# Neighbour aggregation of the attention loop: paired-row PE sums over a full PSUM bank, with the softmax denominator moved to VectorE

A Trainium2 kernel in raw Bass, reviewed for correctness before it was run.

## The reference

~~~python
import numpy as np
import jax
import jax.numpy as jnp
def _softmax(x, axis=-1):
    return jax.nn.softmax(x, axis=axis)
def _gelu(x):
    return jax.nn.gelu(x, approximate=True)
def _silu(x):
    return jax.nn.silu(x)
def _sigmoid(x):
    return jax.nn.sigmoid(x)
def _layernorm(x, axis=-1, eps=1e-05):
    m = jnp.mean(x, axis=axis, keepdims=True)
    v = jnp.var(x, axis=axis, keepdims=True)
    return (x - m) / jnp.sqrt(v + eps)
def _scatter_add(tgt, idx, src, axis=0):
    return tgt.at[idx].add(src)
def _segment_sum(src, seg, n):
    return jax.ops.segment_sum(src, seg, n)
kernel_name = 'mk_gps_d1_gnn_r8_630044'
def setup_inputs(seed: int=0):
    np.random.seed(seed)
    _w = jnp.asarray
    def _rec_inputs():
        import jax
        import jax.numpy as jnp
        _gk = jax.random.key(seed)
        x = -0.003407 + 1.001 * jax.random.normal(jax.random.fold_in(_gk, 1), (6250, 256), jnp.float32)
        _s = jax.random.randint(jax.random.fold_in(_gk, 2), (100000,), 0, 6250, jnp.int32)
        _d = jax.random.randint(jax.random.fold_in(_gk, 3), (100000,), 0, 6250, jnp.int32)
        _loop = jnp.arange(6250, dtype=jnp.int32)
        src = jnp.concatenate([_s, _d, _loop])
        dst = jnp.concatenate([_d, _s, _loop])
        _o = jnp.argsort(dst, stable=True)
        src = src[_o]
        dst = dst[_o]
        edge_weight1 = jax.random.uniform(jax.random.fold_in(_gk, 12), (206250, 1), jnp.float32, 0.0, 1)
        return (x, src, dst, edge_weight1)
    x, src, dst, edge_weight1 = _rec_inputs()
    def _L0_gnn_setup():
        import jax, jax.numpy as jnp
        import numpy as np
        BS = 512
        EMBED = 256
        NHEAD = 8
        HDIM = EMBED // NHEAD
        E = BS * BS
        def _xavier(key, shape):
            lim = float(np.sqrt(6.0 / (shape[0] + shape[1])))
            return jax.random.uniform(key, shape, jnp.float32, -lim, lim)
        key = jax.random.key(seed)
        ks = jax.random.split(key, 6)
        feats = jax.random.normal(ks[0], (BS, EMBED), jnp.float32)
        dst = jnp.repeat(jnp.arange(BS), BS)
        src = jnp.tile(jnp.arange(BS), BS)
        edge_index = jnp.stack([src, dst], axis=1).astype(jnp.int32)
        edge_attr = jnp.zeros((E, 1), jnp.float32)
        return {'feats': feats, 'edge_index': edge_index, 'edge_attr': edge_attr, 'Wq': _xavier(ks[1], (EMBED, EMBED)), 'bq': jnp.zeros((EMBED,), jnp.float32), 'Wk': _xavier(ks[2], (EMBED, EMBED)), 'bk': jnp.zeros((EMBED,), jnp.float32), 'Wv': _xavier(ks[3], (EMBED, EMBED)), 'bv': jnp.zeros((EMBED,), jnp.float32), 'Wo': _xavier(ks[4], (EMBED, EMBED)), 'bo': jnp.zeros((EMBED,), jnp.float32)}
    _L0_gnn_all = _L0_gnn_setup()
    _L0_gnn_in = {k: v for k, v in _L0_gnn_all.items() if k in ('Wq', 'bq', 'Wk', 'bk', 'Wv', 'bv', 'Wo', 'bo')}
    del _L0_gnn_all
    def _L0_mix_setup():
        import jax, jax.numpy as jnp
        import numpy as np
        HEADS, DIM_HEAD = (8, 64)
        EPS = 1e-05
        def instance_norm(t):
            mu = jnp.mean(t, axis=-1, keepdims=True)
            var = jnp.mean((t - mu) ** 2, axis=-1, keepdims=True)
            return (t - mu) * jax.lax.rsqrt(var + EPS)
        key = jax.random.key(seed)
        k1, k2, k3, k4 = jax.random.split(key, 4)
        B, N, D = (8, 1024, 256)
        inner = HEADS * DIM_HEAD
        x = jax.random.normal(k1, (B, N, D), jnp.float32)
        w_qkv = jax.random.normal(k2, (3 * inner, D), jnp.float32) / np.sqrt(D).astype(np.float32)
        w_out = jax.random.normal(k3, (D, inner), jnp.float32) / np.sqrt(inner).astype(np.float32)
        b_out = 0.01 * jax.random.normal(k4, (D,), jnp.float32)
        return {'x': x, 'w_qkv': w_qkv, 'w_out': w_out, 'b_out': b_out}
    _L0_mix_all = _L0_mix_setup()
    _L0_mix_in = {k: v for k, v in _L0_mix_all.items() if k in ('w_qkv', 'w_out', 'b_out')}
    del _L0_mix_all
    def _L0_ffn_setup():
        import math
        import jax, jax.numpy as jnp
        import numpy as np
        CAPACITY_FACTOR = 1.25
        key = jax.random.key(seed)
        ks = jax.random.split(key, 5)
        B, L, D, F, E = (8, 1024, 256, 1024, 8)
        h = jax.random.normal(ks[0], (B, L, D), dtype=jnp.float32)
        gate_w = jax.random.normal(ks[1], (D, E), dtype=jnp.float32) * 0.02
        gate_b = jnp.zeros((E,), dtype=jnp.float32)
        w1 = jax.random.normal(ks[2], (E, D, F), dtype=jnp.float32) * (1.0 / math.sqrt(D))
        b1 = jnp.zeros((E, F), dtype=jnp.float32)
        w2 = jax.random.normal(ks[3], (E, F, D), dtype=jnp.float32) * (1.0 / math.sqrt(F))
        b2 = jnp.zeros((E, D), dtype=jnp.float32)
        return {'h': h, 'gate_w': gate_w, 'gate_b': gate_b, 'w1': w1, 'b1': b1, 'w2': w2, 'b2': b2}
    _L0_ffn_all = _L0_ffn_setup()
    _L0_ffn_in = {k: v for k, v in _L0_ffn_all.items() if k in ('gate_w', 'gate_b', 'w1', 'b1', 'w2', 'b2')}
    del _L0_ffn_all
    return {'x': x, 'src': src, 'dst': dst, 'edge_weight1': edge_weight1, 'L0_gnn_Wq': _L0_gnn_in['Wq'], 'L0_gnn_bq': _L0_gnn_in['bq'], 'L0_gnn_Wk': _L0_gnn_in['Wk'], 'L0_gnn_bk': _L0_gnn_in['bk'], 'L0_gnn_Wv': _L0_gnn_in['Wv'], 'L0_gnn_bv': _L0_gnn_in['bv'], 'L0_gnn_Wo': _L0_gnn_in['Wo'], 'L0_gnn_bo': _L0_gnn_in['bo'], 'L0_mix_w_qkv': _L0_mix_in['w_qkv'], 'L0_mix_w_out': _L0_mix_in['w_out'], 'L0_mix_b_out': _L0_mix_in['b_out'], 'L0_ffn_gate_w': _L0_ffn_in['gate_w'], 'L0_ffn_gate_b': _L0_ffn_in['gate_b'], 'L0_ffn_w1': _L0_ffn_in['w1'], 'L0_ffn_b1': _L0_ffn_in['b1'], 'L0_ffn_w2': _L0_ffn_in['w2'], 'L0_ffn_b2': _L0_ffn_in['b2']}
def reference(x, src, dst, edge_weight1, L0_gnn_Wq, L0_gnn_bq, L0_gnn_Wk, L0_gnn_bk, L0_gnn_Wv, L0_gnn_bv, L0_gnn_Wo, L0_gnn_bo, L0_mix_w_qkv, L0_mix_w_out, L0_mix_b_out, L0_ffn_gate_w, L0_ffn_gate_b, L0_ffn_w1, L0_ffn_b1, L0_ffn_w2, L0_ffn_b2):
    import jax
    import jax.numpy as jnp
    def _L0_gnn_ref(feats, edge_index, edge_attr, Wq, bq, Wk, bk, Wv, bv, Wo, bo):
        import jax, jax.numpy as jnp
        import numpy as np
        BS = 512
        EMBED = 256
        NHEAD = 8
        HDIM = EMBED // NHEAD
        E = BS * BS
        def _xavier(key, shape):
            lim = float(np.sqrt(6.0 / (shape[0] + shape[1])))
            return jax.random.uniform(key, shape, jnp.float32, -lim, lim)
        bs = feats.shape[0]
        scale = 1.0 / np.sqrt(HDIM)
        q = (feats @ Wq.T + bq).reshape(bs, NHEAD, HDIM).transpose(1, 0, 2)
        k = (feats @ Wk.T + bk).reshape(bs, NHEAD, HDIM).transpose(1, 0, 2)
        v = (feats @ Wv.T + bv).reshape(bs, NHEAD, HDIM).transpose(1, 0, 2)
        r, c = (edge_index[:, 0], edge_index[:, 1])
        qe = q[:, c, :]
        ke = k[:, r, :]
        ve = v[:, r, :]
        sim = jnp.einsum('hed,hed->eh', qe, ke) * scale
        m = jax.ops.segment_max(sim, c, num_segments=bs)
        p = jnp.exp(sim - m[c])
        s = jax.ops.segment_sum(p, c, num_segments=bs)
        attn = p / s[c]
        out_e = attn.T[..., None] * ve
        out_e = out_e.transpose(1, 0, 2).reshape(-1, NHEAD * HDIM)
        agg = jax.ops.segment_sum(out_e, c, num_segments=bs)
        return agg @ Wo.T + bo
    def _L0_mix_ref(x, w_qkv, w_out, b_out):
        import jax, jax.numpy as jnp
        import numpy as np
        HEADS, DIM_HEAD = (8, 64)
        EPS = 1e-05
        def instance_norm(t):
            mu = jnp.mean(t, axis=-1, keepdims=True)
            var = jnp.mean((t - mu) ** 2, axis=-1, keepdims=True)
            return (t - mu) * jax.lax.rsqrt(var + EPS)
        B, N, _ = x.shape
        H, Dh = (HEADS, DIM_HEAD)
        qkv = jnp.einsum('bnd,ed->bne', x, w_qkv)
        q, k, v = jnp.split(qkv, 3, axis=-1)
        def to_heads(t):
            return t.reshape(B, N, H, Dh).transpose(0, 2, 1, 3)
        q, k, v = (to_heads(q), to_heads(k), to_heads(v))
        k = instance_norm(k)
        v = instance_norm(v)
        dots = jnp.einsum('bhnd,bhne->bhde', k, v)
        out = jnp.einsum('bhnd,bhde->bhne', q, dots) / N
        out = out.transpose(0, 2, 1, 3).reshape(B, N, H * Dh)
        return jnp.einsum('bne,de->bnd', out, w_out) + b_out
    def _L0_ffn_ref(h, gate_w, gate_b, w1, b1, w2, b2):
        import math
        import jax, jax.numpy as jnp
        import numpy as np
        CAPACITY_FACTOR = 1.25
        B, L, D = h.shape
        E = gate_w.shape[1]
        T = B * L
        C = max(1, math.ceil(CAPACITY_FACTOR * T / E))
        x = h.reshape(T, D)
        logits = x @ gate_w + gate_b
        probs = jax.nn.softmax(logits, axis=-1)
        idx = jnp.argmax(probs, axis=-1)
        prb = jnp.take_along_axis(probs, idx[:, None], axis=1)[:, 0]
        one_hot = jax.nn.one_hot(idx, E, dtype=jnp.float32)
        pos = (jnp.cumsum(one_hot, axis=0) * one_hot).sum(-1).astype(jnp.int32) - 1
        kept = pos < C
        pos_safe = jnp.where(kept, pos, C)
        buf = jnp.zeros((E, C, D), dtype=h.dtype).at[idx, pos_safe].set(x, mode='drop')
        hmid = jax.nn.relu(jnp.einsum('ecd,edf->ecf', buf, w1) + b1[:, None, :])
        ybuf = jnp.einsum('ecf,efd->ecd', hmid, w2) + b2[:, None, :]
        pos_g = jnp.minimum(pos, C - 1)
        y_tok = ybuf[idx, pos_g] * (prb * kept)[:, None]
        y = y_tok.reshape(B, L, D)
        y = jnp.nan_to_num(y, nan=0.0, posinf=10000.0, neginf=-10000.0)
        return y
    edge_index_t = jnp.stack([src, dst], axis=1)
    xn = _layernorm(x, axis=-1)
    x = x + _L0_gnn_ref(xn, edge_index_t, edge_weight1, L0_gnn_Wq, L0_gnn_bq, L0_gnn_Wk, L0_gnn_bk, L0_gnn_Wv, L0_gnn_bv, L0_gnn_Wo, L0_gnn_bo) + _L0_mix_ref(xn[None], L0_mix_w_qkv, L0_mix_w_out, L0_mix_b_out)[0]
    x = x + _L0_ffn_ref(_layernorm(x, axis=-1)[None], L0_ffn_gate_w, L0_ffn_gate_b, L0_ffn_w1, L0_ffn_b1, L0_ffn_w2, L0_ffn_b2)[0]
    return x
_drawn_inputs = setup_inputs
def setup_inputs(seed=0):
    import zlib
    import numpy as np
    out = dict(_drawn_inputs(seed))
    spreads = {'L0_gnn_bq': (0.0, 0.271),
     'L0_gnn_bk': (0.0, 0.8),
     'L0_gnn_bv': (0.0, 0.1),
     'L0_gnn_bo': (0.0, 0.1),
     'L0_ffn_gate_b': (0.0, 0.1),
     'L0_ffn_b1': (0.0, 0.7),
     'L0_ffn_b2': (0.0, 0.498)}
    factors = {'L0_mix_b_out': 4.685}
    for name, (base, spread) in spreads.items():
        noise = np.random.default_rng([zlib.crc32(name.encode()), seed]).standard_normal(out[name].shape)
        drawn = base * np.exp(spread * noise) if base else spread * noise
        out[name] = jnp.asarray(drawn.astype(out[name].dtype))
    for name, factor in factors.items():
        out[name] = (out[name] * factor).astype(out[name].dtype)
    return out
~~~

## The kernel before

This version passed the check below.

Parts that the change does not touch are left out, as marked.

~~~python
import concourse.bass as bass
from concourse import mybir
from contextlib import ExitStack
N = 6250
NT = 49
NP = NT * 128
E = 206250
NB = 1612
NBP = 1664
EP = NBP * 128
D = 256
H = 8
C = 977
CP = 1024
CE = 978
J = 8
RING = 6
ROW = 520
BLK = 64
MB = 72
TW = 5
HR = 258
XW = 514
BATCHES = ((0, 2), (2, 4), (4, 5), (5, 6), (6, 7))
MIX = 16
AUX = 8
CH = 300
QI = 320
WIDE = 50 * QI + 4 * J * ROW
WAIT_ROWS = 21
PER_TILE = 3
PUMP = 2
EPS = 1e-5
BIG = 1e30
# ... lines 35 to 54 left out
def gps_layer_kernel(nc, x, src, dst, wall, ball, wmix, wqm, wout, wo, bo, b_out, gate_w, gate_b, w1, b1, w2, b2, out):
# ... lines 56 to 61 left out
    ALU = mybir.AluOpType
    ACT = mybir.ActivationFunctionType
    AX = mybir.AxisListType
    V, S, T, G, Y = nc.vector, nc.scalar, nc.tensor, nc.gpsimd, nc.sync
    ctx = ExitStack()
    with ctx:
        sems = {}
        def sem(name):
            sems[name] = Sem(ctx.enter_context(nc.semaphore(name)))
            return sems[name]
        A = ctx.enter_context(nc.sbuf_tensor("arena", [128, 53008 - WIDE], f32))
        with nc.sbuf_tensor("lead0", [128, 11776], f32) as _, nc.sbuf_tensor("row_halves", [128, 1024], f32r) as HX, \
                nc.sbuf_tensor("lead1", [128, 3200], f32) as _, nc.sbuf_tensor("front_halves", [128, 4352], f32r) as HF, \
                nc.sbuf_tensor("lead2", [128, 9792], f32) as _, nc.sbuf_tensor("rear_halves", [128, 2496], f32r) as HB:
            pass
        with nc.sbuf_tensor("halves", [128, WIDE], f32r) as HL:
            pass
        R12 = ctx.enter_context(nc.sbuf_tensor("wide", [128, WIDE], f32))
# ... lines 80 to 86 left out
        def dram(name, shape, dt=f32):
            return nc.dram_tensor(name, shape, dt, kind="Internal").ap()
        ps = [ctx.enter_context(nc.psum_tensor(f"ps{i}", [128, 512], f32)) for i in range(8)]
        kv_d = dram("kv_d", [NP, ROW])
        q_d = dram("q_d", [NP, QI])
        dst_d = dram("dst_d", [NBP, 128], i32)
# ... lines 93 to 96 left out
        hb_d = dram("hb_d", [H * CP, HR])
        sv, sa, sp, sg = sem("sv"), sem("sa"), sem("sp"), sem("sg")
        wait = Waits()
        def v(ins):
            return sv.inc(ins)
        def a(ins):
            return sa.inc(ins)
        def g(ins):
            return sg.inc(ins)
        def dma(eng, o, i, s, **kw):
            return s.inc(eng.dma_start(o, i, **kw), 16)
        def product(o, pairs, first=True, last=True):
            for i, (l, r) in enumerate(pairs):
                m = T.matmul(o, l, r, start=(first and i == 0), stop=(last and i == len(pairs) - 1))
            return m
        R0 = take(12544)
        R1 = R12[:, 0:50 * QI]
        R2 = R12[:, 50 * QI:WIDE]
        R3 = take(3848 + TW * (CH + 2) // 2)
        IDX = R12[:, WIDE - 3200:WIDE]
        xnT = R0.rearrange("p (t k n) -> p t k n", k=2, n=128)
        some = A[:, top[0]:top[0] + 264]
        finite = A[:, top[0]:top[0] + 512]
        ident, tri, ones = take(128), take(128), take(128)
        iota = take(128)
        wo_s = r3(take(512), 256)
        M_flat = take(512)
        M = r3(M_flat, 256)
        gbias = take(8)
        gw = r3(take(16), 8)
        e0 = take(1)
        epsc = take(1)
        nodeid = take(50)
        degS, rpS = take(50), take(50)
        rowsT = take(152).bitcast(i16)
        pidx, big49 = take(1), take(1)
        permS = take(50).bitcast(i32)
        slotS = take(50).bitcast(i32)
        tokid = take(50).bitcast(i32)
        valid = take(1)
        offi = take(1).bitcast(i32)
        offf = take(1)
        ixb = [take(J).bitcast(i32) for _ in range(RING)]
        alpha = [take(8) for _ in range(RING)]
        permc = take(1).bitcast(i32)
        S_sb = take(8 * (J + 2))
        means = [take(256) for _ in range(2)]
        ixs = take(1).bitcast(i32)
        nsl = take(64).bitcast(i32)
        acc = take(264)
        peak = take(8)
        Db = take(72)
        rin = take(8)
        pre = [512]
        def temp(n):
            pre[0] += n
            assert pre[0] <= 2048
            return R3[:, pre[0] - n:pre[0]]
        trib = temp(64).bitcast(bf16)
        e1 = temp(1)
        onesb = temp(64).bitcast(bf16)
        vals = r3(temp(NT * 3), 3)
        rank = temp(50).bitcast(i32)
        start_ = temp(50)
        sml = [temp(64) for _ in range(3)]
        S.preload_act_table_set("natural_log_exp_and_others")
        t_c = g(G.memset(ident, 0.0))
        t_c1 = g(G.memset(tri, 1.0))
        t_c2 = g(G.memset(ones, 1.0))
        wait(G, t_c2)
        t_id = g(G.affine_select(out=ident, in_=ident, compare_op=ALU.not_equal, fill=1.0, base=0,
                                 pattern=[[-1, 128]], channel_multiplier=1))
        t_tri = g(G.affine_select(out=tri, in_=tri, compare_op=ALU.is_gt, fill=0.0, base=0,
                                  pattern=[[1, 128]], channel_multiplier=-1))
        io_i = sml[0].bitcast(i32)
        t_io = g(G.iota(R3[:, 0:128].bitcast(i32), pattern=[[1, 128]], base=0, channel_multiplier=0))
        t_nd = g(G.iota(io_i[:, 0:50], pattern=[[1, 50]], base=0, channel_multiplier=NT))
        g(G.iota(tokid, pattern=[[128, 50]], base=0, channel_multiplier=1))
# ... lines 175 to 201 left out
        W = r3(R2[:, 0:1536], 768)
# ... lines 203 to 287 left out
        t = v(V.scalar_tensor_tensor(out=lo, in0=hi, scalar=-float(NT), in1=firsts, op0=ALU.mult, op1=ALU.add))
        v(V.tensor_tensor(oneH, iota.unsqueeze(1).to_broadcast([128, NB13, 128]), hi.unsqueeze(2).to_broadcast([128, NB13, 128]), ALU.is_equal))
        wait(V, t)
        t = v(V.tensor_tensor(oneL, iota[:, 0:NT].unsqueeze(1).to_broadcast([128, NB13, NT]),
                              lo.unsqueeze(2).to_broadcast([128, NB13, NT]), ALU.is_equal))
        wait(T, t)
        for i in range(NB13):
# ... lines 295 to 323 left out
        QUARTERS = [(0, 13), (13, 26), (26, 39), (39, 50)]
# ... lines 325 to 354 left out
        def ranks():
# ... lines 356 to 363 left out
            for c0, c1 in QUARTERS:
                t = v(V.tensor_tensor(less[:, c0:c1, :], rows[:, c0:c1, :],
                                      nodeid[:, c0:c1].unsqueeze(2).to_broadcast([128, c1 - c0, 128]), ALU.is_lt))
                yield
                wait(V, t)
                t = v(V.tensor_reduce(fine[:, c0:c1], less[:, c0:c1, :], AX.X, ALU.add))
                yield
            wait(V, t)
# ... lines 372 to 385 left out
            for c0, c1 in QUARTERS:
                c1 = min(c1, NT)
                t = v(V.tensor_tensor(OHc[:, c0:c1, :], iota.unsqueeze(1).to_broadcast([128, c1 - c0, 128]),
                                      fine[:, c0:c1].unsqueeze(2).to_broadcast([128, c1 - c0, 128]), ALU.is_equal))
                yield
            wait(T, t, t_tn)
# ... lines 392 to 416 left out
            for q in range(14):
                if q < 13:
                    b = ps[5 + 2 * (q % 2)]
                    wait(T, read.get(q - 2))
                    for i in range(min(4, NT - 4 * q)):
                        c = 4 * q + i
                        T.matmul(b[:, i * 128:(i + 1) * 128], start_[:, c:c + 1].to_broadcast([128, 128]), ident, start=True, stop=False)
                        m = T.matmul(b[:, i * 128:(i + 1) * 128], trib, OHc[:, c, :], start=False, stop=True)
                    made[q] = sp.inc(m)
# ... lines 426 to 494 left out
        def tables(t_tb, digit):
# ... lines 496 to 514 left out
            wait(T, t_ds)
            t = sp.inc(T.transpose(ps[5][0:50, 0:128], degS, ident))
            yield
            yield
            wait(V, t)
            mxd = sml[2]
            mtmp = sml[0]
            t = v(V.tensor_reduce(mxd[0:50, 0:1], ps[5][0:50, 0:128], AX.X, ALU.max))
            wait(V, t)
            t = v(V.tensor_scalar(out=mxd[0:50, 1:2], in0=mxd[0:50, 0:1], scalar1=float(J - 1), scalar2=float(J), op0=ALU.add, op1=ALU.max))
# ... lines 525 to 534 left out
            wait(T, t)
            T.matmul(ps[5][0:1, 128:178], mxd[0:50, 4:5], ident[0:50, 0:50], start=True, stop=True)
            t = sp.inc(T.matmul(ps[5][0:50, 192:193], tri[0:50, 0:50], mxd[0:50, 5:6], start=True, stop=True))
            t_i = v(V.tensor_copy(nth[:, 0:128], iota))
# ... lines 539 to 565 left out
            v(V.tensor_copy(nsl[0:1, 0:NT], mtmp[0:1, 0:NT]))
            v(V.tensor_reduce(mtmp[0:1, 50:51], few, AX.X, ALU.add))
            yield
            yield
# ... lines 570 to 614 left out
            t_nch = v(V.tensor_tensor(maskT[:, :, :, 0:J],
                                      r3(iota[:, 0:BLK], J).unsqueeze(1).to_broadcast([128, NT + 1, BLK // J, J]),
                                      degS.unsqueeze(2).unsqueeze(3).to_broadcast([128, NT + 1, BLK // J, J]), ALU.is_ge))
            wait(V, (sv, sv.n))
            t_nch = v(V.memset(maskT[:, :, 0, J], 1.0))
# ... lines 620 to 644 left out
        def mix_mean():
            wait(V, t_w2)
            t = v(V.tensor_reduce(mean, wmx.rearrange("p k (g d) -> p (k g) d", d=64), AX.X, ALU.add))
            wait(V, t)
            return v(V.tensor_scalar(out=mean, in0=mean, scalar1=1.0 / 64, scalar2=None, op0=ALU.mult))
# ... lines 650 to 656 left out
        for grp in range(7):
            for j in range(7):
# ... lines 659 to 674 left out
                for k in range(2):
                    t_tp[t] = sp.inc(T.transpose(pt[:, k * 128:(k + 1) * 128], xbuf[grp % 3][:, j, k * 128:(k + 1) * 128], ident))
                wait(S, t_tp[t])
                t_xT[t] = a(S.activation(xnT[:, t, :, :], r3(pt[:, 0:256], 128), ACT.Copy))
# ... lines 679 to 691 left out
                for u in tiles:
# ... lines 693 to 703 left out
                    wait(Y, t_bias[u])
                    dma(Y, kv_d[u * 128:(u + 1) * 128, :], stage[u % 3][:, 0:ROW], s_st[u % 3])
                    t_st[u % 3] = dma(Y, q_d[u * 128:(u + 1) * 128, 0:256], stage[u % 3][:, ROW:ROW + 256], s_st[u % 3])
                    if 16 <= u < 32:
                        i = u - 16
# ... lines 709 to 730 left out
        t_wm = v(V.tensor_tensor(W0.rearrange("p k (g d) -> p (k g) d", d=64), wmx.rearrange("p k (g d) -> p (k g) d", d=64),
                                 mean.unsqueeze(2).to_broadcast([128, 32, 64]), ALU.subtract))
        e_fr = sem("e_fr").h
        def grant(n, *tokens):
# ... lines 735 to 737 left out
        grant(RING - 1, t_bias[NT - 1], *t_st, (s_xn, s_xn.n), t_wm)
        kvb = [b.rearrange("p (j n) -> p j n", n=ROW) for b in
               [z[:, i * J * ROW:(i + 1) * J * ROW] for z, i in ((R2, 0), (R0, 0), (R0, 1), (R2, 2), (R2, 3), (R2, 1))]]
        kvv = [b[:, :, 256:ROW].rearrange("p j (h e) -> p j h e", e=33) for b in kvb]
        prod = R3[:, 0:2048]
        slow, kvs, q_row, o_row = prod[:, 0:256], prod[:, 256:256 + ROW], prod[:, 776:776 + QI], prod[:, 1096:1352]
        sp_ = R0[:, 12416:12512]
        mo = [R0[:, 11392:11648], *means]
        aT = r3(R0[:, 11648:11904], 128)
        acc3 = acc.rearrange("p (h e) -> p h e", e=33)
        psE = [ps[0], ps[1], ps[5]]
        xm = [R0[:, 8320 + 512 * i:8576 + 512 * i] for i in range(RING)]
        xr = [R0[:, 8576 + 512 * i:8832 + 512 * i] for i in range(RING)]
        brow = R0[0:1, 11904:12416]
        xw_ = [r3(b, 128) for b in (R0[:, 10368:10624], R0[:, 10624:10880], R1[:, NT * QI:NT * QI + 256])]
        raw = R0[:, 10880:11392]
        wq_s, wou_s = r3(R0[:, 8320:9344], 256), r3(R0[:, 9344:10368], 256)
        T1 = R0[:, 10368:11392]
        dsb = R0[:, 11904:12416]
        kv_sb = [M_flat, dsb]
        k_ps, v_ps = ps[4][:, 0:256], ps[4][:, 256:512]
        ssq, rr_, eps64 = st[:, 0:8], st[:, 8:16], st[:, 16:17]
        xm3 = [r3(b, 128) for b in xm]
        S_ps = S_sb
        S3 = S_ps.rearrange("p (j h) -> p j h", h=8)
        p_ps = ps[3][:, 0:8 * J]
        p3 = p_ps.rearrange("p (j h) -> p j h", h=8)
        D3 = Db.rearrange("p (j h) -> p j h", h=8)
        q_ps = ps[2][:, 0:256]
        qsf = R1
        ixf = R1.bitcast(i32)
        mkf = R3[:, 2048:2048 + (NT + 1) * MB // 2].bitcast(bf16)
        base_ps = [ps[4][:, 0:256], ps[7][:, 0:256]]
        def esem(n):
            return sem("e_" + n).h
        e_arr = [esem(f"arr{i}") for i in range(RING)]
        e_d, e_e, e_pv, e_sc, e_al, e_dm = [esem(n) for n in ("d", "e", "pv", "sc", "al", "dm")]
        e_prod, e_red, e_mask, e_max, e_n0, e_n1, e_n2, e_n3 = [esem(n) for n in
            ("prod", "red", "mask", "max", "n0", "n1", "n2", "n3")]
        e_fin, e_tp, e_at, e_wo, e_ao = [esem(n) for n in ("fin", "tp", "at", "wo", "ao")]
        e_x, e_bs = [[esem(f"{n}{i}") for i in range(RING)] for n in ("x", "bs")]
        e_xs, e_ix, e_i0, e_go, e_q = [esem(n) for n in ("xs", "ix", "i0", "go", "q")]
        e_bp, e_bc, e_br = [esem(n) for n in ("bp", "bc", "br")]
        e_kv, e_ke, e_k1, e_k2, e_k3, e_ks, e_kz, e_dz, e_wm = [esem(n) for n in
            ("kv", "ke", "k1", "k2", "k3", "ks", "kz", "dz", "wm")]
        e_xw = [esem(f"xw{i}") for i in range(3)]
        s_ag = sem("s_ag")
        e_so, e_si, e_sa, e_sd, e_se, e_sl, e_sg = [esem(n) for n in ("so", "si", "sa", "sd", "se", "sl", "sg")]
        l_fin, l_tp, l_at, l_wo, l_ao, l_sc = [esem(n) for n in ("lfin", "ltp", "lat", "lwo", "lao", "lsc")]
        loop = ExitStack()
        block = loop.enter_context(nc.Block())
        def regs(e, pre, names, init):
            out_ = []
            for n, i in zip(names, init):
                r = e.alloc_register(pre + n)
                e.reg_mov(r, i)
                out_.append(r)
            return out_
        def val(e, r, hi=1 << 24):
            return e.snap(r, min_val=0, max_val=hi)
        UNITS = 2 * NT
        def aligned(e, kind, end, hint=False):
            return nc.Fori(0, end, engines=(kind,))
        def rounds(e, pre, body, step, between, aux=AUX, kind=None):
            def turns(end, hint=False):
                return aligned(e, kind, end, hint) if kind is not None else e.Fori(0, end)
            (cnt_,) = regs(e, pre, ["cnt"], [1])
            e.reg_load(cnt_, nsl[0:1, 62:63])
            e.reg_add(cnt_, cnt_, -(MIX + 2 + AUX))
            with turns(MIX, True):
                for k in range(RING):
                    body(k, mix=True, i=k)
            for i in range(2 * RING):
                body(i % RING, join=step, i=i)
            between[0]()
            with turns(aux):
                for k in range(RING):
                    body(k, aux=True)
            between[1]()
            with turns(val(e, cnt_)):
                for k in range(RING):
# ... lines 819 to 883 left out
        def _(e):
            g_, freed, n_, ns, tl, ld, so, w2 = regs(
                e, "g_", ["g", "freed", "n", "ns", "tl", "ld", "so", "w2"], [0, 1, 0, 0, 0, 0, 0, 0])
            e.wait_ge(sv.h, t_rg[0][1])
            e.wait_ge(e_ix, RING)
            e.nop().then_inc(e_go, 1)
            def body(k):
# ... lines 891 to 897 left out
                def fetch(j):
                    e.indirect_dma_start(out=kvb[k][:, j, :], out_offset=None, in_=kv_d,
                                         in_offset=bass.IndirectOffsetOnAxis(ap=ixb[k][:, j:j + 1], axis=0)).then_inc(e_arr[k], 16)
                with e.If_eq(n_, J):
# ... lines 902 to 907 left out
            def late_row():
                e.reg_add(so, so, 1)
                e.reg_add(w2, w2, 16)
                e.wait_ge(e_so, so)
                e.nop().then_inc(e_dm, 1)
                e.indirect_dma_start(out=ixs, out_offset=None, in_=src_d, in_offset=bass.IndirectOffsetOnAxis(ap=offi, axis=1)
                                     ).then_inc(e_si, 16)
                e.wait_ge(e_si, w2)
                e.nop().then_inc(e_dm, 1)
                e.indirect_dma_start(out=kvs, out_offset=None, in_=kv_d, in_offset=bass.IndirectOffsetOnAxis(ap=ixs, axis=0)
                                     ).then_inc(e_sa, 16)
            def late_tile():
                e.reg_add(so, so, 1)
                e.reg_add(ld, ld, 1)
                e.wait_ge(e_so, so)
                e.nop().then_inc(e_dm, 1)
                e.indirect_dma_start(out=q_row, out_offset=None, in_=q_d, in_offset=bass.IndirectOffsetOnAxis(ap=permc, axis=0)
                                     ).then_inc(e_sg, 16)
                late_rows(e, ns, late_row)
                e.wait_ge(s_ag.h, 16 * NT)
# ... lines 928 to 943 left out
        def _(e):
            g_, gn, ns, tl, ld, sd, f_, qa, ix_, o_at, tp, u, bc, bd = regs(
                e, "a_", ["g", "gn", "ns", "tl", "ld", "sd", "f", "qa", "ix", "o_at", "tp", "u", "bc", "bd"],
                [0, 1, 0, 0, 0, 0, 0, 0, 0, 0, 0, 0, 0, 1])
            e.nop().then_inc(e_ao, 1)
# ... lines 949 to 1021 left out
            def body(k, mix=False, join=None, aux=False, i=0):
                record()
                e.wait_ge(e_prod, gn)
                query()
                e.activation(p_ps, Db[:, 0:8 * J], ACT.Exp)
                e.activation(alpha[k], D3[:, J, :], ACT.Exp).then_inc(e_e, 1)
                indices((k + 1) % RING)
                if mix:
# ... lines 1030 to 1047 left out
            def late_row():
                e.reg_add(sd, sd, 1)
                e.wait_ge(e_sd, sd)
                e.activation(sp_[:, 32:48], sp_[:, 16:32], ACT.Exp).then_inc(e_se, 1)
            def late_tile():
                e.reg_add(ld, ld, 1)
# ... lines 1054 to 1060 left out
        def _(e):
            cg, f_, tp, bp, xw, mw, ns, tl, ld = regs(
                e, "t_", ["g", "f", "tp", "bp", "xw", "mw", "ns", "tl", "ld"], [0, 0, 0, 0, 0, 16, 0, 0, 0])
            e.wait_ge(sv.h, sv.n)
            for i in (1, 2, 0):
                m = e.matmul(psE[i][:, 0:264], ident, some, start=True, stop=True)
            m.then_inc(e_fr, 1)
            def base_of(k):
                o = base_ps[k % 2]
                e.matmul(o, ident, xr[k], start=True, stop=False)
                for i in range(2):
                    e.matmul(o, xm3[k][:, i, :], M[:, i, :], start=False, stop=False)
# ... lines 1073 to 1085 left out
            e.wait_ge(e_dz, 1)
            e.matmul(ps[7][:, :], ident, dsb, start=True, stop=False)
            e.wait_ge(e_xw[0], 16)
            keys_values(0, 0)
            def mix_step(i):
                e.wait_ge(e_ks, cg)
                dots((i + 1) % 2)
                t = (i + 1) // 2
                if i % 2 == 1:
                    e.wait_ge(e_xw[t % 3], mw)
                e.wait_ge(e_ke, cg)
                keys_values(t % 3, (i + 1) % 2)
            def join(i):
# ... lines 1099 to 1118 left out
                                         start=(h == 0), stop=(h == 3))
                    m.then_inc(e_kv, 1)
            def first_base():
                e.wait_ge(e_ke, UNITS + 3)
                e.wait_ge(e_br, 32)
                e.wait_ge(e_xs, 48)
                base_of(RING - 1)
            def turn(k):
                e.reg_add(tp, tp, 1)
                e.wait_ge(e_fin, tp)
                e.nop().then_inc(e_dm, 1)
                e.wait_ge(e_ao, tp)
                e.transpose(ps[6][:, 0:128], mo[k % 3][:, 0:128], ident)
                e.transpose(ps[6][:, 128:256], mo[k % 3][:, 128:256], ident).then_inc(e_tp, 1)
            def project():
                e.wait_ge(e_at, tp)
                e.matmul(ps[6][:, 256:512], aT[:, 0, :], wo_s[:, 0, :], start=True, stop=False)
                e.matmul(ps[6][:, 256:512], aT[:, 1, :], wo_s[:, 1, :], start=False, stop=True).then_inc(e_wo, 1)
            def record():
                e.reg_add(cg, cg, 1)
                e.load([f_], tabF[:, bass.ds(val(e, cg, CH - 14) * TW + 2, 1)])
            def body(k, mix=False, join=None, aux=False, i=0):
                b = (k - 1) % RING
                record()
                if mix and i == RING - 1:
                    e.reg_add(mw, mw, 16)
                if aux:
                    e.reg_add(bp, bp, 1)
                    if k == 0:
                        e.reg_add(xw, xw, 32)
                with e.If_eq(f_, 1):
                    turn(k)
                e.wait_ge(e_pv, cg)
                for j in range(J):
                    m = e.matmul(psE[(k + 1) % 3][:, 0:264], ident, kvb[b][:, j, 256:ROW], start=(j == 0), stop=(j == J - 1))
                m.then_inc(e_fr, 1)
                if mix:
                    mix_step(i)
                if join is not None:
                    join(i)
                with e.If_eq(f_, 1):
                    project()
                if aux:
                    e.wait_ge(e_x[k], xw)
                    e.wait_ge(e_bc, bp)
                    base_of(k)
            rounds(e, "t_", body, join, (first_base, lambda: None))
            for k in range(2):
                record()
                with e.If_eq(f_, 1):
                    turn(k)
                    project()
            def late_tile():
                e.reg_add(ld, ld, 1)
                e.wait_ge(e_ao, NT + 1)
                e.nop().then_inc(e_dm, 1)
                e.wait_ge(l_fin, ld)
                e.transpose(ps[6][:, 0:128], mo[0][:, 0:128], ident)
                e.transpose(ps[6][:, 128:256], mo[0][:, 128:256], ident).then_inc(l_tp, 1)
                e.wait_ge(l_at, ld)
                e.matmul(ps[6][:, 256:512], aT[:, 0, :], wo_s[:, 0, :], start=True, stop=False)
                e.matmul(ps[6][:, 256:512], aT[:, 1, :], wo_s[:, 1, :], start=False, stop=True).then_inc(l_wo, 1)
            late_tiles(e, ns, tl, late_tile)
        @block.vector
        def _(e):
            cg, cn, c6, arr, p, f_, tf, ns, tl, ld, so, sa_, sg_, sl, se = regs(
                e, "v_", ["g", "cn", "c6", "arr", "p", "f", "tf", "ns", "tl", "ld", "so", "sa", "sg", "sl", "se"],
                [0, 1, RING - 3, 16 * J, 0, 0, 0, 0, 0, 0, 0, 0, 0, 0, 0])
            e.wait_ge(sv.h, sv.n)
            e.wait_ge(s_q.h, s_q.n)
            e.wait_ge(s_q0.h, s_q0.n)
            e.memset(acc, 0.0)
            for b in (S_ps, p_ps, *alpha):
                i = e.memset(b, 0.0)
            i.then_inc(e_n0, 1)
            e.wait_ge(e_n0, 1)
            e.wait_ge(e_fr, RING)
            e.memset(dsb, 0.0).then_inc(e_dz, 1)
            e.memset(kvb[RING - 1][:, :, 256:ROW], 0.0).then_inc(sv.h, 1)
            e.wait_ge(sv.h, sv.n + 1)
            e.memset(S3[:, J, :], -BIG)
            e.memset(S3[:, J + 1, :], -0.1 * BIG).then_inc(e_n0, 1)
            e.wait_ge(e_n0, 2)
            e.wait_ge(e_q, 1)
            def link(ins):
                e.reg_add(sl, sl, 1)
                ins.then_inc(e_sl, 1)
                e.wait_ge(e_sl, sl)
            def divide(out_, done):
                e.tensor_scalar(out=rin, in0=acc3[:, :, 32], scalar1=1e-30, scalar2=None, op0=ALU.max).then_inc(e_n2, 1)
                e.wait_ge(e_n2, tf)
                e.reciprocal(rin, rin).then_inc(e_n3, 1)
                e.wait_ge(e_n3, tf)
                e.tensor_tensor(out_.rearrange("p (h d) -> p h d", d=32), acc3[:, :, 0:32],
                                rin.unsqueeze(2).to_broadcast([128, 8, 32]), ALU.mult).then_inc(done, 1)
            def scores(k, count, arrived):
                e.wait_ge(e_arr[k], arrived)
                e.tensor_tensor(prod.rearrange("p (j n) -> p j n", n=256), kvb[k][:, :, 0:256],
                                q_ps.unsqueeze(1).to_broadcast([128, J, 256]), ALU.mult).then_inc(e_prod, 1)
                e.wait_ge(e_prod, count)
                e.tensor_reduce(S_ps[:, 0:8 * J], prod.rearrange("p (n d) -> p n d", d=32), AX.X, ALU.add).then_inc(e_red, 1)
            scores(0, 1, 16 * J)
            def record(k):
                e.reg_add(cg, cg, 1)
                e.reg_add(c6, c6, 1)
                e.load([arr, p, f_], tabF[:, bass.ds(val(e, cg, CH - 14) * TW, 3)])
            def total(k):
                e.wait_ge(e_fr, c6)
                e.tensor_tensor(acc, acc, psE[(k + 1) % 3][:, 0:264], ALU.add).then_inc(e_sc, 1)
            def tile_end(k):
                with e.If_eq(f_, 1):
                    e.reg_add(tf, tf, 1)
                    e.wait_ge(e_sc, cg)
                    divide(mo[k % 3], e_fin)
            def fade(k):
                e.wait_ge(e_sc, cg)
                e.tensor_tensor(acc3, acc3, alpha[(k + 3) % RING].unsqueeze(2).to_broadcast([128, 8, 33]), ALU.mult).then_inc(e_al, 1)
            def body(k):
                b = (k - 1) % RING
                record(k)
                e.reg_add(cn, cn, 1)
                m_now = mkf[:, bass.ds(val(e, p, (NT + 1) * MB - J - 1), J + 1)]
                total(k)
                tile_end(k)
                e.wait_ge(e_e, cg)
                e.tensor_tensor(kvv[b], kvv[b], p3.unsqueeze(3).to_broadcast([128, J, 8, 33]), ALU.mult).then_inc(e_pv, 1)
                e.wait_ge(e_red, cg)
                e.tensor_tensor(S3[:, 0:J + 1, :], S3[:, 0:J + 1, :], m_now.unsqueeze(2).to_broadcast([128, J + 1, 8]), ALU.add
                                ).then_inc(e_mask, 1)
                e.wait_ge(e_mask, cg)
                e.tensor_reduce(peak, S_ps.rearrange("p (j h) -> p h j", h=8), AX.X, ALU.max).then_inc(e_max, 1)
                e.wait_ge(e_max, cg)
                e.tensor_tensor(D3, S3[:, 0:J + 1, :], peak.unsqueeze(1).to_broadcast([128, J + 1, 8]), ALU.subtract).then_inc(e_d, 1)
                e.wait_ge(e_d, cg)
                e.tensor_copy(S3[:, J, :], peak)
                fade(k)
                scores((k + 1) % RING, cn, arr)
            (cnt_,) = regs(e, "v_", ["cnt"], [1])
            e.reg_load(cnt_, nsl[0:1, 62:63])
            with aligned(e, mybir.EngineType.DVE, val(e, cnt_), hint=False):
                for k in range(RING):
                    body(k)
            for k in range(2):
                record(k)
                total(k)
                tile_end(k)
                link(e.memset(sp_[:, 64:65], 0.0))
                fade(k)
                e.wait_ge(e_al, cg)
                e.nop().then_inc(e_dm, 1)
            def late_row():
                e.reg_add(so, so, 1)
                e.reg_add(se, se, 1)
                e.reg_add(sa_, sa_, 16)
                e.tensor_scalar(out=sp_[:, 64:65], in0=sp_[:, 65:66], scalar1=0.0, scalar2=-BIG, op0=ALU.is_le, op1=ALU.mult)
                link(e.tensor_copy(offi, offf))
                e.nop().then_inc(e_so, 1)
                e.wait_ge(e_sa, sa_)
                link(e.tensor_tensor(slow, kvs[:, 0:256], q_row[:, 0:256], ALU.mult))
                link(e.tensor_reduce(sp_[:, 0:8], slow.rearrange("p (h d) -> p h d", d=32), AX.X, ALU.add))
                link(e.tensor_scalar(out=sp_[:, 0:8], in0=sp_[:, 0:8], scalar1=sp_[:, 64:65], scalar2=None, op0=ALU.add))
                link(e.tensor_tensor(sp_[:, 8:16], sp_[:, 0:8], peak, ALU.max))
                e.tensor_tensor(sp_[:, 16:24], sp_[:, 0:8], sp_[:, 8:16], ALU.subtract)
                link(e.tensor_tensor(sp_[:, 24:32], peak, sp_[:, 8:16], ALU.subtract))
                e.tensor_copy(peak, sp_[:, 8:16]).then_inc(e_sd, 1)
                e.wait_ge(e_se, se)
                link(e.tensor_tensor(acc3, acc3, sp_[:, 40:48].unsqueeze(2).to_broadcast([128, 8, 33]), ALU.mult))
                link(e.tensor_tensor(slow.rearrange("p (h d) -> p h d", d=32),
                                     kvs[:, 256:ROW].rearrange("p (h e) -> p h e", e=33)[:, :, 0:32],
                                     sp_[:, 32:40].unsqueeze(2).to_broadcast([128, 8, 32]), ALU.mult))
                e.tensor_tensor(acc3[:, :, 0:32], acc3[:, :, 0:32], slow.rearrange("p (h d) -> p h d", d=32), ALU.add)
                e.tensor_tensor(acc3[:, :, 32], acc3[:, :, 32], sp_[:, 32:40], ALU.add)
                e.tensor_scalar(out=offf, in0=offf, scalar1=1.0, scalar2=float(E), op0=ALU.add, op1=ALU.min)
                link(e.tensor_scalar(out=sp_[:, 65:66], in0=sp_[:, 65:66], scalar1=-1.0, scalar2=None, op0=ALU.add))
                e.nop().then_inc(e_dm, 1)
            def late_tile():
                e.reg_add(ld, ld, 1)
                e.reg_add(tf, tf, 1)
                e.reg_add(sg_, sg_, 16)
                e.reg_add(so, so, 1)
                e.wait_ge(e_tp, NT)
                e.tensor_copy(permc, permS[:, bass.ds(val(e, tl, NT), 1)])
                e.tensor_copy(offf, rpS[:, bass.ds(val(e, tl, NT), 1)])
                e.tensor_copy(sp_[:, 65:66], degS[:, bass.ds(val(e, tl, NT), 1)])
                e.memset(peak, -0.1 * BIG)
                link(e.memset(acc, 0.0))
                e.nop().then_inc(e_so, 1)
                e.wait_ge(e_sg, sg_)
                e.nop().then_inc(e_dm, 1)
                late_rows(e, ns, late_row)
# ... lines 1309 to 1318 left out
        XH = R12[:, 0:NT * XW].rearrange("p (t w) -> p t w", w=XW)
# ... lines 1320 to 1352 left out
        def turn_h(u):
            pt = ps[4 + u % 3]
            wait(T, t_h[u], t_hT.get(u - 3))
            for k in range(2):
                m = T.transpose(pt[:, k * 128:(k + 1) * 128], XH[:, u, 256 + k * 128:256 + (k + 1) * 128], ident)
            t_ = sp.inc(m)
            wait(S, t_, t_lg.get(u - 3))
# ... lines 1360 to 1365 left out
        def logits(grp):
            wait(V, t_lg[grp * 7 + 6])
            t_ld[grp] = v(V.tensor_tensor(e3(L)[:, grp * 7:grp * 7 + 7, :], e3(gate_ps[grp % 2][:, 0:56]),
                                          gbias.unsqueeze(1).to_broadcast([128, 7, 8]), ALU.add))
        def route(g0, g1):
            c0, c1 = 7 * g0, 7 * g1
            n = c1 - c0
            l, ex, q_ = [e3(z)[:, c0:c1, :] for z in (L, Ex, q1)]
            col = lambda z: z[:, c0:c1]
            bc = lambda z: z[:, c0:c1].unsqueeze(2).to_broadcast([128, n, 8])
            rowe = lambda r: r.unsqueeze(1).to_broadcast([128, n, 8])
            oh = ohs[:, 0:8 * (n + 1)].rearrange("p (e c) -> p e c", e=8)
            pr = pre_[:, 0:8 * (n + 1)].rearrange("p (e c) -> p e c", e=8)
            rs_ = reset[:, 0:8 * (n + 1)].rearrange("p (e c) -> p e c", e=8)
            ce = lambda z: z.rearrange("p e c -> p c e")
            wait(V, t_ld[g1 - 1])
            seq(V.tensor_reduce(col(mx), l, AX.X, ALU.max))
            t = v(V.tensor_tensor(l, l, bc(mx), ALU.subtract))
            wait(S, t)
# ... lines 1385 to 1390 left out
            wait(V, t)
            seq(V.tensor_reduce(col(sm), ex, AX.X, ALU.add))
            seq(V.reciprocal(col(sm), col(sm)))
            yield
            seq(V.tensor_tensor(ex, ex, bc(sm), ALU.mult))
            seq(V.tensor_reduce(col(pm), ex, AX.X, ALU.max))
            v(V.tensor_copy(XH[:, c0:c1, 513], col(pm)))
            seq(V.tensor_tensor(q_, ex, bc(pm), ALU.is_equal))
            seq(V.tensor_tensor(q_, q_, rowe(rev), ALU.mult))
            seq(V.tensor_reduce(col(wv), q_, AX.X, ALU.max))
            seq(V.tensor_tensor(ce(oh[:, :, 1:n + 1]), bc(wv), rowe(rev), ALU.is_equal))
            if c1 == NT:
# ... lines 1403 to 1410 left out
            seq(V.tensor_tensor(q_, ce(oh[:, :, 1:n + 1]), rowe(off8), ALU.mult))
            seq(V.tensor_reduce(col(bs), q_, AX.X, ALU.add))
            yield
            wait(V, tm)
            t_rt[0] = v(V.tensor_tensor(q_, ce(b[:, 0:8 * n].rearrange("p (e c) -> p e c", e=8)), ce(oh[:, :, 1:n + 1]), ALU.mult))
            wait(V, t_rt[0])
            seq(V.tensor_reduce(col(pos), q_, AX.X, ALU.add))
            seq(V.tensor_scalar(out=col(kept), in0=col(pos), scalar1=float(C), scalar2=None, op0=ALU.is_lt))
            if c1 == NT:
# ... lines 1420 to 1554 left out
        COLS = [(0, 490), (490, 488)]
# ... lines 1556 to 1630 left out
def kernel(x, src, dst, edge_weight1, L0_gnn_Wq, L0_gnn_bq, L0_gnn_Wk, L0_gnn_bk, L0_gnn_Wv, L0_gnn_bv, L0_gnn_Wo,
# ... lines 1632 to 1649 left out
    for name, arr in arrays.items():
        arr = np.ascontiguousarray(arr)
        feed["in_" + name] = arr
        args.append(nc.dram_tensor("in_" + name, arr.shape, mybir.dt.from_np(arr.dtype), kind="ExternalInput").ap())
    out = nc.dram_tensor("out_0", (N, D), mybir.dt.float32, kind="ExternalOutput").ap()
# ... lines 1655 to 1658 left out
~~~

## The change

The loop sums eight weighted neighbour rows per trip with identity matmuls. The change feeds two rows per matmul, as 2 x 8 x 32 = 512 columns, so four matmuls replace eight, and VectorE folds the two halves of the bank into `acc`. The ones column leaves the product. The denominator now comes from a reduction of `p_ps` into three rotating `weight` tiles, added to `acc3[:, :, 32]` with the same three-trip delay as the PSUM sum.

~~~diff
--- before.py
+++ after.py
@@ -137,8 +137,9 @@
         offi = take(1).bitcast(i32)
         offf = take(1)
         ixb = [take(J).bitcast(i32) for _ in range(RING)]
         alpha = [take(8) for _ in range(RING)]
+        weight = [take(8) for _ in range(3)]
         permc = take(1).bitcast(i32)
         S_sb = take(8 * (J + 2))
         means = [take(256) for _ in range(2)]
         ixs = take(1).bitcast(i32)
@@ -781,9 +782,9 @@
         e_kv, e_ke, e_k1, e_k2, e_k3, e_ks, e_kz, e_dz, e_wm = [esem(n) for n in
             ("kv", "ke", "k1", "k2", "k3", "ks", "kz", "dz", "wm")]
         e_xw = [esem(f"xw{i}") for i in range(3)]
         s_ag = sem("s_ag")
-        e_so, e_si, e_sa, e_sd, e_se, e_sl, e_sg = [esem(n) for n in ("so", "si", "sa", "sd", "se", "sl", "sg")]
+        e_so, e_si, e_sa, e_sd, e_se, e_sl, e_sg, e_s1 = [esem(n) for n in ("so", "si", "sa", "sd", "se", "sl", "sg", "s1")]
         l_fin, l_tp, l_at, l_wo, l_ao, l_sc = [esem(n) for n in ("lfin", "ltp", "lat", "lwo", "lao", "lsc")]
         loop = ExitStack()
         block = loop.enter_context(nc.Block())
         def regs(e, pre, names, init):
@@ -1148,10 +1149,10 @@
                         e.reg_add(xw, xw, 32)
                 with e.If_eq(f_, 1):
                     turn(k)
                 e.wait_ge(e_pv, cg)
-                for j in range(J):
-                    m = e.matmul(psE[(k + 1) % 3][:, 0:264], ident, kvb[b][:, j, 256:ROW], start=(j == 0), stop=(j == J - 1))
+                for j in range(0, J, 2):
+                    m = e.matmul(psE[(k + 1) % 3][:, :], ident, kvv[b][:, j:j + 2, :, 0:32], start=(j == 0), stop=(j == J - 2))
                 m.then_inc(e_fr, 1)
                 if mix:
                     mix_step(i)
                 if join is not None:
@@ -1187,9 +1188,9 @@
             e.wait_ge(sv.h, sv.n)
             e.wait_ge(s_q.h, s_q.n)
             e.wait_ge(s_q0.h, s_q0.n)
             e.memset(acc, 0.0)
-            for b in (S_ps, p_ps, *alpha):
+            for b in (S_ps, p_ps, *alpha, *weight):
                 i = e.memset(b, 0.0)
             i.then_inc(e_n0, 1)
             e.wait_ge(e_n0, 1)
             e.wait_ge(e_fr, RING)
@@ -1223,9 +1224,13 @@
                 e.reg_add(c6, c6, 1)
                 e.load([arr, p, f_], tabF[:, bass.ds(val(e, cg, CH - 14) * TW, 3)])
             def total(k):
                 e.wait_ge(e_fr, c6)
-                e.tensor_tensor(acc, acc, psE[(k + 1) % 3][:, 0:264], ALU.add).then_inc(e_sc, 1)
+                two = psE[(k + 1) % 3].rearrange("p (i h d) -> p i h d", i=2, d=32)
+                e.tensor_tensor(acc3[:, :, 0:32], acc3[:, :, 0:32], two[:, 0], ALU.add).then_inc(e_s1, 1)
+                e.tensor_tensor(acc3[:, :, 32], acc3[:, :, 32], weight[k % 3], ALU.add)
+                e.wait_ge(e_s1, cg)
+                e.tensor_tensor(acc3[:, :, 0:32], acc3[:, :, 0:32], two[:, 1], ALU.add).then_inc(e_sc, 1)
             def tile_end(k):
                 with e.If_eq(f_, 1):
                     e.reg_add(tf, tf, 1)
                     e.wait_ge(e_sc, cg)
@@ -1240,9 +1245,11 @@
                 m_now = mkf[:, bass.ds(val(e, p, (NT + 1) * MB - J - 1), J + 1)]
                 total(k)
                 tile_end(k)
                 e.wait_ge(e_e, cg)
-                e.tensor_tensor(kvv[b], kvv[b], p3.unsqueeze(3).to_broadcast([128, J, 8, 33]), ALU.mult).then_inc(e_pv, 1)
+                e.tensor_tensor(kvv[b][:, :, :, 0:32], kvv[b][:, :, :, 0:32], p3.unsqueeze(3).to_broadcast([128, J, 8, 32]), ALU.mult
+                                ).then_inc(e_pv, 1)
+                e.tensor_reduce(weight[k % 3], p_ps.rearrange("p (j h) -> p h j", h=8), AX.X, ALU.add)
                 e.wait_ge(e_red, cg)
                 e.tensor_tensor(S3[:, 0:J + 1, :], S3[:, 0:J + 1, :], m_now.unsqueeze(2).to_broadcast([128, J + 1, 8]), ALU.add
                                 ).then_inc(e_mask, 1)
                 e.wait_ge(e_mask, cg)
~~~

## The check

The check is the build for the chip, then a run in the instruction-level simulator with its race detector on. The run must end, and the outputs must be finite and agree with the reference within bounds. The ways it can end:

A. it passes
B. a data race: two accesses to the same memory (SBUF, PSUM or DRAM) that nothing orders, a PSUM bank conflict among them
C. a semaphore race: a wait that different increments can meet, or an increment or clear that is not ordered with a wait and can change what the wait sees
D. deadlock or hang: instructions wait on each other for ever, whether the build finds the cycle, the simulator stops, or the run times out
E. NaN or inf turns up in an output or on the way
F. wrong values: finite, but they differ from the reference by more than the check allows
G. a read of memory that was never written or still holds another tile's data, or an access out of bounds
H. the build refuses the kernel: no space, an operand or instruction that the hardware rules do not allow, or a check of the builder such as low-precision accumulation
I. the chip stops the program with an error

## The review, before the run

**First three trips of `total` (least trusted).** `c6` starts at `RING - 3` = 3, so trips 1 to 3 wait for `e_fr` >= 4, 5, 6. The prologue has already raised `e_fr` to 6. Those trips therefore read psE[1], psE[2] and psE[0] before any neighbour matmul has written them.

The design accepts junk there, because `fade` multiplies `acc` by alpha[3], alpha[4] and alpha[5], all still 0 from the memset. That works only if the junk is finite, since NaN * 0 is NaN.

The priming line is `e.matmul(psE[i][:, 0:264], ident, some, start=True, stop=True)`. It covers exactly the 264 columns the old `total` read. The new `total` reads `two[:, 1]`, which is columns 256 to 511, so 264 to 511 depend on earlier phases.

- ps[5]: closed. `ranks` writes four 128-column blocks into `ps[5 + 2 * (q % 2)]`, which is all 512 columns.
- ps[0] and ps[1]: no visible line writes columns 264 to 511. The 768-wide projection (`W = r3(R2[:, 0:1536], 768)`) needs two banks. A 512 + 256 split over neighbouring banks would leave half of one unwritten. That a priming matmul exists at all hints that leftovers were not enough.

If either tail was never written, the simulator's NaN fill enters `acc` in the first trips. It survives the zero fade and every later alpha, and reaches `mo` through `divide`. A 512-column `finite` view exists, but the priming does not use it.

**Delay of `weight`.** Trip n adds `weight[k % 3]` and later overwrites it. The value added was made in trip n-3, as was the PE sum in `psE[(k + 1) % 3]`. RING = 6 is a multiple of 3, so the wrap holds. Tail k = 0, 1 matches loop k = 3, 4. The tiles are zeroed under `e_n0`. Safe.

**`p_ps` lifetime.** The new reduce follows `e.wait_ge(e_e, cg)`. ScalarE overwrites `p_ps` only after `e.wait_ge(e_prod, gn)`. From its start value, `gn` appears to be one ahead of the trip count, and that increment comes from the later `scores` on the same in-order engine. Safe on that reading.

**PSUM reuse.** PE rewrites a psE bank after `e.wait_ge(e_pv, cg)`, and that product follows all three adds of `total`. No visible user shares psE columns 264 to 511 during the loop: q is ps[2], p ps[3], keys and values ps[4], turn ps[6], dots ps[7].

**`acc` ordering.** The second half-add waits for `e_s1` >= cg, and there is one `e_s1` increment per record, in the tail too. The column-32 add is disjoint from both half-adds, and `late_row` already issues the same adjacent pair without a wait. `divide` and `fade` wait for `e_sc` on the last add, which covers the earlier ones on the same queue. The previous `fade` is covered by the `e_prod` wait in `scores`, or by `e_al` in the tail.

**Ring buffers.** `e_fr` still gets one increment per trip, after the last matmul, so the refetch condition is unchanged.

**Shapes and rules.** The moving operand is [128, 2, 8, 32] with steps 520, 33, 1: 512 fp32 columns, one bank. The Trainium skill's TensorE page allows 512 moving columns for every dtype. The output is flat [128, 512], so the builder must accept equal sizes with different ranks; this is likely. Each vector instruction has at most one PSUM input. The product has three free dims.

**Space.** The visible takes sum to 20296 of 20368 arena columns after the change. Takes in the omitted lines would have to stay within 72.

**Numerics.** Masked p is 0, so summing p equals summing p times one, assuming the ones column holds 1. Only fp32 summation order changes.

Every suspicion closes on a line of code except the unprimed bank tails.

A 0.39, B 0.03, C 0.01, D 0.02, E 0.40, F 0.03, G 0.08, H 0.03, I 0.01

Forecast: E

## The result

The version read memory that it had not written, or went out of bounds.

~~~text
RuntimeError: Attempt to read data for psum tensor ps1 (id: 2) accessed memory that's partially uninitialized
~~~

## The repair

A later version passed the same check. Against the failing version:

~~~diff
--- before.py
+++ after.py
@@ -1058,19 +1058,19 @@
                 e.wait_ge(l_wo, ld)
                 e.activation(o_row, ps[6][:, 256:512], ACT.Copy).then_inc(l_ao, 1)
             late_tiles(e, ns, tl, late_tile)
         @block.tensor
         def _(e):
             cg, f_, tp, bp, xw, mw, ns, tl, ld = regs(
                 e, "t_", ["g", "f", "tp", "bp", "xw", "mw", "ns", "tl", "ld"], [0, 0, 0, 0, 0, 16, 0, 0, 0])
             e.wait_ge(sv.h, sv.n)
             for i in (1, 2, 0):
-                m = e.matmul(psE[i][:, 0:264], ident, some, start=True, stop=True)
+                m = e.matmul(psE[i][:, :], ident, finite, start=True, stop=True)
             m.then_inc(e_fr, 1)
             def base_of(k):
                 o = base_ps[k % 2]
                 e.matmul(o, ident, xr[k], start=True, stop=False)
                 for i in range(2):
                     e.matmul(o, xm3[k][:, i, :], M[:, i, :], start=False, stop=False)
                 e.matmul(o, ones[0:1, :], brow[:, 0:256], start=False, stop=False)
                 e.matmul(o, ones[0:1, :], brow[:, 256:512], start=False, stop=True).then_inc(e_bp, 1)
             def keys_values(slot, half):
@@ -1220,20 +1220,20 @@
                 e.tensor_reduce(S_ps[:, 0:8 * J], prod.rearrange("p (n d) -> p n d", d=32), AX.X, ALU.add).then_inc(e_red, 1)
             scores(0, 1, 16 * J)
             def record(k):
                 e.reg_add(cg, cg, 1)
                 e.reg_add(c6, c6, 1)
                 e.load([arr, p, f_], tabF[:, bass.ds(val(e, cg, CH - 14) * TW, 3)])
             def total(k):
                 e.wait_ge(e_fr, c6)
                 two = psE[(k + 1) % 3].rearrange("p (i h d) -> p i h d", i=2, d=32)
+                e.tensor_tensor(acc3[:, :, 32], acc3[:, :, 32], weight[k % 3], ALU.add)
                 e.tensor_tensor(acc3[:, :, 0:32], acc3[:, :, 0:32], two[:, 0], ALU.add).then_inc(e_s1, 1)
-                e.tensor_tensor(acc3[:, :, 32], acc3[:, :, 32], weight[k % 3], ALU.add)
                 e.wait_ge(e_s1, cg)
                 e.tensor_tensor(acc3[:, :, 0:32], acc3[:, :, 0:32], two[:, 1], ALU.add).then_inc(e_sc, 1)
             def tile_end(k):
                 with e.If_eq(f_, 1):
                     e.reg_add(tf, tf, 1)
                     e.wait_ge(e_sc, cg)
                     divide(mo[k % 3], e_fin)
             def fade(k):
                 e.wait_ge(e_sc, cg)
~~~

## Which parts matter

Each of these was run through the same check:

- only the part of the repair at lines 1067 to 1067 (from `m = e.matmul(psE[i][:, 0:264], ident, some, start=True, stop=True)`) of the failing version: failed with a data race ("RaceCondition: Single-core race (core 0) / WRITE(arena) without proper synchronization with prior op READ(arena) which is DVE instruction #519, but this WRITE is only synchronized with DVE instructions through #518. / Prior Instruction I-7604 : DVE TensorTensor out=[dt.float32@arena_set+19976:[[20368, 128], [33, 8]]] in=[dt.float32@arena_set+19976:[[20368, 128], [33, 8]], dt.float32@arena_set+19262:[[20368, 128], [1, 8]]] op=AluOpType.add ")
- only the part of the repair at lines 1229 to 1230 (from `e.tensor_tensor(acc3[:, :, 0:32], acc3[:, :, 0:32], two[:, 0], ALU.add`) of the failing version: read memory that it had not written, or went out of bounds, as before

## Why

**The fault that stopped the run.** The change widens the read in `total` from `psE[(k + 1) % 3][:, 0:264]` to the whole bank. It does this through `two = psE[(k + 1) % 3].rearrange("p (i h d) -> p i h d", i=2, d=32)`. The priming matmul was left as `m = e.matmul(psE[i][:, 0:264], ident, some, start=True, stop=True)`.

In trip 1, `cg` = 1, `c6` = 4 and k = 0, so the bank is psE[1] = ps[1]. `e_fr` has already reached 6, because VectorE passes `e.wait_ge(e_fr, RING)` before its loop; the body of `grant` is left out, but the count fits 5 from `grant(RING - 1, ...)` and 1 from the priming. The wait for 4 therefore passes at once, and no neighbour matmul stands behind it.

The half `two[:, 0]` is columns 0 to 255, all primed. The half `two[:, 1]` is columns 256 to 511. Columns 256 to 263 are primed and 264 to 511 had not all been written, so the tool reports `ps1` as "partially uninitialized". That points to the second half-add.

**The fault behind it.** With only the priming line repaired, the run fails with a data race. The printed instruction is the column-32 add. Its third address, 19262, can be identified by counting the takes:
- `acc3[:, :, 32]` is at 19976, so `acc` starts at 19944.
- From `weight[0]` to `acc` the takes are 24 + 1 + 80 + 512 + 1 + 64 = 682.
- 19944 - 682 = 19262, which is `weight[0]`, so the body has k % 3 = 0.

In code order the first half-add carries `e_s1`, then comes the column-32 add with no increment, then `e.wait_ge(e_s1, cg)`. That wait covers the half-add (#518) and not the column-32 add (#519).

Later in the same body, `e.tensor_reduce(weight[k % 3], ...)` overwrites the tile that #519 reads. The only waits on `e_sc` in this body are in `tile_end`, under `If_eq(f_, 1)`, and in `fade`, which comes after the reduce. On a trip without a tile end, nothing the checker credits orders that read before the write.

The message does not print the writer. The second half-add's write to columns 0 to 31 is ruled out by the repaired version. There a column-32 add stands directly before an unsynchronised write of those columns, and it passed.

**The repair.** Line 1067 primes all 512 columns from `finite`. This is a cure: the junk is now written and finite, and `fade` multiplies it by an alpha that is still zero. Moving the column-32 add ahead of the half-add that carries `e_s1` makes the existing wait cover it. This orders the read of `weight` before the reduce with no new semaphore.

Both parts are needed. The priming alone raced, and the reorder alone still read unwritten memory. Only the priming line bears on the reported error.

**Not settled.** The run stopped at ps1, so it does not show whether the tail of ps[0] was also unwritten. For ps[5] the visible lines of `ranks` write all 512 columns, as the review said.

## On a chip

On a chip the unwritten columns would hold whatever earlier work left, since the Trainium skill's PSUM page says that data persists across kernels within a process and that the first kernel of a fresh process reads 0.0 everywhere. Finite leftovers would be wiped by the zero alphas in `fade`, but a NaN or infinity would leave a NaN in `acc`, which reaches `mo` through `divide`. For the race on `weight`, nothing shown says whether the chip would ever let the later write pass the earlier read.

## The review in hindsight

The review found the cause of the failure, down to columns 264 to 511, the unchanged priming line and the `finite` view that the priming does not use. It chose E because it assumed that "the simulator's NaN fill enters `acc` in the first trips". The simulator refused the partly unwritten read itself, so G was the letter for its own finding, and it gave G only 0.08.

It missed the second fault. "Trip n adds `weight[k % 3]` and later overwrites it" was closed as safe on the trip delay, the wrap and the zeroing of the tiles, without asking what orders that read before that write. The `acc` paragraph's "`divide` and `fade` wait for `e_sc` on the last add" is right for `acc`, but it does not protect `weight`. In the body, `fade` stands after the reduce and `divide` runs only at a tile end. The column-32 add has no increment and follows the one that `e_s1` counts, so the visible code left the pair unordered on a trip without a tile end. The claim that every suspicion but the bank tails "closes on a line of code" was therefore too strong.

## What to carry to other kernels

When a read of PSUM is widened, find every write that primes or seeds the bank and check that its extent grew too, above all for the first trips of a pipelined loop that read before the real producer has run. For a new rotating buffer, check the overwrite against the last read as well as the trip delay. A wait covers only instructions up to the one that carries the increment, so a read placed between that instruction and the wait is not ordered by it.
